# A change to a kernel

A Trainium2 kernel in Tile for eight cores. Each change is traced through the code before it is run; then its result is given, and at the end why.

## The inputs

From the reference program:

~~~python
kernel_name = 'mk_prb_d1_jaxref_r4_b132f3'
~~~

The reference program's inputs, by name, type and shape, before any split over the cores:

~~~text
L0_attn_x: bfloat16 [4, 2048, 256]
L0_attn_Wq: bfloat16 [256, 1024]
L0_attn_bq: bfloat16 [1024]
L0_attn_Wk: bfloat16 [256, 1024]
L0_attn_bk: bfloat16 [1024]
L0_attn_Wv: bfloat16 [256, 1024]
L0_attn_bv: bfloat16 [1024]
L0_attn_Wo: bfloat16 [1024, 256]
L0_attn_bo: bfloat16 [256]
L0_ffn_Wq: bfloat16 [256, 256]
L0_ffn_routers: bfloat16 [255, 256]
L0_ffn_leaf_keys: bfloat16 [256, 256]
L0_ffn_leaf_values: bfloat16 [256, 256]
L0_ffn_Wout_w: bfloat16 [256, 256]
L0_ffn_Wout_b: bfloat16 [256]
~~~

## The kernel

This version passes the check below.

~~~python
import concourse.bass as bass
import concourse.tile as tile
from concourse import mybir
from concourse.libnrt import get_dma_mask_from_physical, logical_to_physical_core_id
BF = mybir.dt.bfloat16
F32 = mybir.dt.float32
ACTF = mybir.ActivationFunctionType
ALU = mybir.AluOpType
EPS_LN = 1e-5
EPS_DEN = 1e-6
E1 = 2.718281828459045
NCH = 8
NARM = 128
GROUPS = [(0, 2), (2, 4), (4, 5), (5, 6), (6, 7), (7, 8)]
def input_shard_spec():
    return {"L0_attn_x": (("core_a", "core_b"), "hbm", None)}
def _peer(arm, rank):
    base = arm.logical - arm.logical % 8
    phys = logical_to_physical_core_id(base + rank, arm.node_id_4)
    return phys % 8, arm.pa.rid, get_dma_mask_from_physical(int(arm) % 128, phys)
def kernel(tc, ins, outs):
    nc = tc.nc
    x = ins["L0_attn_x"]
    out = outs[0]
    outv = out.rearrange("b (h c p) f -> (b h) p c f", h=2, c=NCH, p=128)
    row = lambda b: b.rearrange("(o n) -> o n", o=1)
    with (
        tc.sbuf_pool(name="sb", bufs=1) as sb,
        tc.sbuf_pool(name="wk", bufs=3) as wk,
        tc.manual_schedule(),
    ):
        X = sb.tile([128, NCH, 256], BF, name="X")
        xv = x.rearrange("b (c p) f -> p (b c) f", p=128)
        W = {n: sb.tile([128, 2, 1024], BF, name="W" + n) for n in "kvq"}
        R = {n: sb.tile([128, 1024], BF, name="R" + n) for n in "kv"}
        R["q"] = R["k"]
        brow = {n: sb.tile([1, 1024], BF, name="brow" + n) for n in "kv"}
        brow["q"] = brow["k"]
        Wo = sb.tile([128, 8, 256], BF, name="Wo")
        FWq = sb.tile([128, 2, 256], BF, name="FWq")
        RT_n = sb.tile([128, 2, 256], BF, name="RT_n")
        LV = sb.tile([128, 2, 256], BF, name="LV")
        WO2 = sb.tile([128, 2, 256], BF, name="WO2")
        b1 = sb.tile([128, 256], BF, name="b1")
        b2 = sb.tile([128, 256], BF, name="b2")
        ident = sb.tile([128, 128], BF, name="ident")
        mask = sb.tile([128, 2, 4, 128], BF, name="mask")
        neg1 = sb.tile([128, 1], F32, name="neg1")
        epsln = sb.tile([128, 1], F32, name="epsln")
        junk = sb.tile([128, 1], F32, name="junk")
        Rst = sb.tile([128, 8, 65], BF, name="Rst")
        XN = sb.tile([128, NCH, 256], BF, name="XN")
        Vx = sb.tile([128, NCH, 16, 65], BF, name="Vx")
        nc.sync.dma_start(out=X[:, 0:2, :], in_=xv[:, 0:2, :])
        nc.scalar.dma_start(out=X[:, 2:4, :], in_=xv[:, 2:4, :])
        nc.sync.dma_start(out=X[:, 4:6, :], in_=xv[:, 4:6, :])
        nc.scalar.dma_start(out=X[:, 6:8, :], in_=xv[:, 6:8, :])
        nc.vector.memset(neg1[:], -1.0)
        nc.vector.memset(epsln[:], EPS_LN / (E1 * E1))
        nc.vector.memset(XN[:, :, 0:1], 1.0)
        nc.vector.memset(RT_n[:, 1, :], 0.0)
        nc.scalar.activation(out=junk[:], in_=epsln[:], func=ACTF.Sqrt, bias=epsln[:])
        nc.gpsimd.memset(ident[:], 1.0)
        nc.gpsimd.affine_select(out=ident[:], in_=ident[:], pattern=[[1, 128]], compare_op=ALU.is_equal,
                                fill=0.0, base=0, channel_multiplier=-1)
        kv = lambda w: w.rearrange("(k p) n -> p k n", p=128)
        def load_w(n, eng):
            w, b = ins["L0_attn_W" + n], ins["L0_attn_b" + n]
            eng.dma_start(out=W[n][:], in_=kv(w))
            eng.dma_start(out=R[n][:], in_=w[0:1, :].to_broadcast([128, 1024]))
            eng.dma_start(out=brow[n][:], in_=row(b))
        wkd = ins["L0_attn_Wk"]
        for h in range(2):
            hs = slice(h * 512, (h + 1) * 512)
            nc.sync.dma_start(out=W["k"][:, :, hs], in_=kv(wkd)[:, :, hs])
            nc.sync.dma_start(out=R["k"][:, hs], in_=wkd[0:1, hs].to_broadcast([128, 512]))
            if h == 0:
                nc.sync.dma_start(out=brow["k"][:], in_=row(ins["L0_attn_bk"]))
        rt = ins["L0_ffn_routers"]
        nc.gpsimd.dma_start(out=RT_n[:, 0, :], in_=rt[0:128, :])
        nc.gpsimd.dma_start(out=RT_n[0:127, 1, :], in_=rt[128:255, :])
        nc.gpsimd.dma_start(out=LV[:], in_=kv(ins["L0_ffn_leaf_values"]))
        nc.gpsimd.dma_start(out=WO2[:], in_=kv(ins["L0_ffn_Wout_w"]))
        nc.gpsimd.dma_start(out=FWq[:], in_=kv(ins["L0_ffn_Wq"]))
        nc.gpsimd.memset(Rst[:], 0.0)
        nc.gpsimd.memset(Vx[:, :, :, 64:65], 1.0)
        load_w("v", nc.sync)
        nc.sync.dma_start(out=b1[:], in_=row(ins["L0_attn_bo"]).to_broadcast([128, 256]))
        nc.sync.dma_start(out=b2[:], in_=row(ins["L0_ffn_Wout_b"]).to_broadcast([128, 256]))
        nc.sync.dma_start(out=Wo[:], in_=ins["L0_attn_Wo"].rearrange("(t p) n -> p t n", p=128))
        land = [sb.tile([128, 8, b - a, 256], BF, name=f"land{g}") for g, (a, b) in enumerate(GROUPS)]
        with tc.collective(replica_groups=[list(range(8))],
                           shared_outs=[Rst[:]] + [l[:] for l in land], sems=1 + len(GROUPS)) as cc:
            p8_cm = tc.psum_pool(name="p8", bufs=1)
            p8 = p8_cm.__enter__()
            free = list(range(8))
            held = {}
            def bank(shape, dt, name, at=None, hold=False):
                if at is None:
                    at = free.pop(0)
                    if not hold:
                        free.append(at)
                t = p8.tile(shape, dt, name=name, tag=f"b{at}")
                if hold:
                    held[id(t)] = at
                return t
            xnT = sb.tile([128, 2, 1024], BF, name="xnT")
            st6 = sb.tile([128, NCH, 6], F32, name="st6")
            mv = sb.tile([128, NCH, 2], F32, name="mv")
            rs = sb.tile([128, NCH], F32, name="rs")
            def warm(n):
                pw = bank([128, 512], F32, "warm")
                for i in range(n):
                    nc.tensor.matmul(pw[:, 0:128], lhsT=ident[:], rhs=ident[:], start=True, stop=True)
            def ln_a(h):
                cr = range(4 * h, 4 * h + 4)
                for c in cr:
                    nc.vector.bn_stats(out=st6[:, c, :], in_=X[:, c, :])
                    if c % 4:
                        nc.vector.bn_aggr(out=mv[:, c - 1, :], in_=st6[:, c - 1, :])
                nc.vector.bn_aggr(out=mv[:, 4 * h + 3, :], in_=st6[:, 4 * h + 3, :])
                nc.scalar.activation(out=rs[:, 4 * h:4 * h + 4], in_=mv[:, 4 * h:4 * h + 4, 1], func=ACTF.Sqrt,
                                     bias=epsln[:], scale=1.0 / (E1 * E1))
            def ln_b(h):
                h0 = 4 * h
                nc.vector.reciprocal(rs[:, h0:h0 + 4], rs[:, h0:h0 + 4])
                for c in range(h0, h0 + 4):
                    nc.vector.tensor_scalar(out=XN[:, c, 1:256], in0=X[:, c, 1:256], scalar1=mv[:, c, 0:1],
                                            scalar2=rs[:, c:c + 1], op0=ALU.subtract, op1=ALU.mult)
            def ln_c(q):
                ptx = bank([128, 2, 2, 128], BF, "ptx")
                for ci in range(2):
                    for k in range(2):
                        nc.tensor.transpose(ptx[:, k, ci, :], XN[:, 2 * q + ci, k * 128:(k + 1) * 128], ident[:])
                dst = xnT[:, :, q * 256:(q + 1) * 256]
                src = ptx[:].rearrange("p k c t -> p k (c t)")
                if q >= 2:
                    nc.vector.tensor_copy(dst, src)
                else:
                    nc.scalar.copy(dst, src)
                if q == 1:
                    nc.scalar.activation(out=junk[:], in_=neg1[:], func=ACTF.Exp, bias=neg1[:])
            ff = {}
            G = sb.tile([128, 2, 256], BF, name="G")
            P = sb.tile([128, 2, 256], BF, name="P")
            def transpose_w(src):
                p = bank([128, 2, 2, 128], BF, "pw", hold=True)
                for k in range(2):
                    for m in range(2):
                        nc.tensor.transpose(p[:, k, m, :], src[:, m, k * 128:(k + 1) * 128], ident[:])
                return p
            def evac_w(p, name):
                d = sb.tile([128, 2, 256], BF, name=name)
                nc.scalar.copy(d[:], p[:].rearrange("p k m n -> p k (m n)"))
                free.append(held.pop(id(p)))
                return d
            def prep_w(n, eng, h0=0, h1=1024):
                w = h1 - h0
                eng.tensor_tensor(out=W[n][:, :, h0:h1], in0=W[n][:, :, h0:h1],
                                  in1=R[n][:, h0:h1].unsqueeze(1).to_broadcast([128, 2, w]), op=ALU.subtract)
                eng.tensor_scalar(
                    out=W[n][0:1, 0, h0:h1], in0=brow[n][:, h0:h1], scalar1=0.0 if n == "v" else 1.0, scalar2=E1,
                    op0=ALU.add, op1=ALU.mult)
            fq = sb.tile([128, 2, 256], BF, name="fq")
            f0 = sb.tile([128, 2], F32, name="f0")
            warm(36)
            wtr = [transpose_w(RT_n), transpose_w(LV)]
            warm(8)
            ln_a(0)
            ln_a(1)
            ln_b(0)
            ln_b(1)
            for q in range(4):
                ln_c(q)
                if q == 1:
                    wtr.append(transpose_w(WO2))
            prep_w("k", nc.gpsimd, 0, 256)
            prep_w("k", nc.gpsimd, 256, 512)
            prep_w("k", nc.gpsimd, 512, 1024)
            load_w("q", nc.sync)
            nc.vector.tensor_copy(f0[:], FWq[:, :, 0])
            for k in range(2):
                nc.vector.tensor_scalar(out=fq[:, k, :], in0=FWq[:, k, :], scalar1=f0[:, k:k + 1], scalar2=None,
                                        op0=ALU.subtract)
            prep_w("v", nc.gpsimd)
            prep_w("q", nc.gpsimd)
            bs = sb.tile([128, 256], F32, name="bs")
            nc.gpsimd.tensor_tensor(out=bs[:], in0=b1[:], in1=b2[:], op=ALU.add)
            nc.gpsimd.tensor_scalar_mul(bs[:], bs[:], 1.0 / 128)
            nc.gpsimd.memset(mask[:], 1.0)
            nc.gpsimd.affine_select(out=mask[:], in_=mask[:], pattern=[[0, 2], [0, 4], [1, 128]], compare_op=ALU.is_ge,
                                    fill=0.0, base=0, channel_multiplier=-1)
            cs = lambda c: slice(c * 128, (c + 1) * 128)
            KT = sb.tile([128, 8, 1024], BF, name="KT")
            QT = sb.tile([128, 8, 1024], BF, name="QT")
            def proj(w, dst, t):
                for half in range(2):
                    hs = slice(half * 512, (half + 1) * 512)
                    ps = bank([128, 512], F32, "psj")
                    for k in range(2):
                        nc.tensor.matmul(ps[:], lhsT=w[:, k, t * 128:(t + 1) * 128], rhs=xnT[:, k, hs],
                                         start=(k == 0), stop=(k == 1))
                    e = wk.tile([128, 512], BF, name="e")
                    nc.scalar.activation(out=e[:], in_=ps[:], func=ACTF.Exp, scale=1.0 / E1)
                    nc.vector.scalar_tensor_tensor(out=dst[:, t, hs], in0=e[:], scalar=E1, in1=ps[:],
                                                   op0=ALU.min, op1=ALU.max)
            def ffn_g2():
                pg = bank([128, 2, 256], F32, "pg")
                for cb in range(2):
                    for k in range(2):
                        nc.tensor.matmul(pg[:, cb, :], lhsT=fq[:, k, cb * 128:(cb + 1) * 128], rhs=ff["rtT"][:, k, :],
                                         start=(k == 0), stop=(k == 1))
                nc.vector.tensor_copy(G[:], pg[:])
            lvs = sb.tile([128, 2, 2, 128], BF, name="lvs")
            def ffn_p1():
                pair = ff["lvT"][:].rearrange("p k (n two) -> p k n two", two=2)
                nc.gpsimd.tensor_tensor(out=lvs[:, :, 0, :], in0=pair[:, :, :, 1], in1=pair[:, :, :, 0], op=ALU.add)
                nc.gpsimd.tensor_tensor(out=lvs[:, :, 1, :], in0=pair[:, :, :, 1], in1=pair[:, :, :, 0], op=ALU.subtract)
            def ffn_p2():
                pp = bank([128, 2, 256], F32, "pp")
                for mb in range(2):
                    for k in range(2):
                        nc.tensor.matmul(pp[:, mb, :], lhsT=lvs[:, k, mb, :], rhs=ff["woT"][:, k, :],
                                         start=(k == 0), stop=(k == 1))
                nc.vector.scalar_tensor_tensor(out=P[:, 0, :], in0=pp[:, 0, :], scalar=1.0 / 256, in1=bs[:],
                                               op0=ALU.mult, op1=ALU.add)
                nc.vector.tensor_scalar_mul(P[:, 1, :], pp[:, 1, :], 1.0 / 256)
            T = sb.tile([128, NCH, 128], F32, name="T")
            t7T = sb.tile([128, 1024], BF, name="t7T")
            def gates(h):
                pz = bank([128, 4, 128], F32, "pz")
                for ci in range(4):
                    c = 4 * h + ci
                    for k in range(2):
                        nc.tensor.matmul(pz[:, ci, 0:127], lhsT=xnT[:, k, cs(c)], rhs=G[:, k, 0:127],
                                         start=(k == 0), stop=(k == 1))
                nc.scalar.activation(out=T[:, 4 * h:4 * h + 4, 0:127], in_=pz[:, :, 0:127], func=ACTF.Tanh,
                                     scale=0.5 / E1)
            def gates7(h):
                hs = slice(h * 512, (h + 1) * 512)
                pz = bank([128, 512], F32, "pz7")
                for k in range(2):
                    nc.tensor.matmul(pz[:], lhsT=G[:, k, 127:255], rhs=xnT[:, k, hs], start=(k == 0), stop=(k == 1))
                nc.scalar.activation(out=t7T[:, hs], in_=pz[:], func=ACTF.Tanh, scale=0.5 / E1)
            lp = [sb.tile([128, NCH, 1 << l], BF, name=f"lp{l}") for l in range(8)]
            nc.gpsimd.memset(lp[0][:], 1.0)
            tm = sb.tile([128, NCH, 64], F32, name="tm")
            def tree(l):
                n = 1 << l
                nv = lp[l + 1][:].rearrange("p c (n two) -> p c n two", two=2)
                tl = T[:, :, n - 1:2 * n - 1]
                m = tm[:, :, 0:n]
                nc.gpsimd.tensor_tensor(out=m, in0=tl, in1=lp[l][:], op=ALU.mult)
                nc.gpsimd.tensor_tensor(out=nv[:, :, :, 1], in0=lp[l][:], in1=m, op=ALU.add)
                nc.gpsimd.tensor_tensor(out=nv[:, :, :, 0], in0=lp[l][:], in1=m, op=ALU.subtract)
            lpT = sb.tile([128, 2, 1024], BF, name="lpT")
            def lptr(h):
                hs = slice(h * 512, (h + 1) * 512)
                pl = bank([128, 4, 128], BF, "pl")
                for ci in range(4):
                    nc.tensor.transpose(pl[:, ci, :], lp[7][:, 4 * h + ci, :], ident[:])
                nc.scalar.copy(lpT[:, 0, hs], pl[:].rearrange("p c t -> p (c t)"))
                nc.gpsimd.tensor_tensor(out=lpT[:, 1, hs], in0=t7T[:, hs], in1=lpT[:, 0, hs], op=ALU.mult)
            Sb = sb.tile([128, NCH, 8, 65], BF, name="Sb")
            Sf = [sb.tile([128, 8, 65], F32, name=f"Sf{i}") for i in range(5)]
            KTOK = {}
            def ktr(c):
                ptk = bank([128, 8, 128], BF, "ptk")
                for t in range(8):
                    nc.tensor.transpose(ptk[:, t, :], KT[:, t, cs(c)], ident[:])
                kt = wk.tile([128, 8, 128], BF, name="kt")
                if c in (0, 7):
                    nc.vector.tensor_copy(kt[:], ptk[:])
                else:
                    nc.scalar.copy(kt[:], ptk[:])
                KTOK[c] = kt
            def vproj(c):
                for half in range(2):
                    ps = bank([128, 512], F32, "psv")
                    for k in range(2):
                        nc.tensor.matmul(ps[:], lhsT=xnT[:, k, cs(c)], rhs=W["v"][:, k, half * 512:(half + 1) * 512],
                                         start=(k == 0), stop=(k == 1))
                    vsrc, vdst = ps[:].rearrange("p (h e) -> p h e", e=64), Vx[:, c, 8 * half:8 * half + 8, 0:64]
                    if c in (2, 4, 6):
                        nc.vector.tensor_scalar_mul(vdst, vsrc, 1.0 / E1)
                    else:
                        nc.scalar.mul(vdst, vsrc, 1.0 / E1)
            def state(c):
                kt = KTOK.pop(c)
                for a in range(2):
                    asl = slice(4 * a, 4 * a + 4)
                    ps = bank([128, 4, 65], F32, "pst")
                    for p in range(4):
                        t = 4 * a + p
                        for par in range(2):
                            nc.tensor.matmul(ps[par * 64:(par + 1) * 64, p, :],
                                             lhsT=kt[:, t, par * 64:(par + 1) * 64],
                                             rhs=Vx[:, c, 2 * t + par, :], start=True, stop=True)
                    cur = Sf[c % 5][:, asl] if c < NCH - 1 else Sb[:, c, asl]
                    if c == 0:
                        nc.vector.tensor_copy(cur, ps[:])
                    else:
                        nc.vector.tensor_tensor(out=cur, in0=ps[:], in1=Sf[(c - 1) % 5][:, asl], op=ALU.add)
                if c < NCH - 2:
                    nc.gpsimd.tensor_copy(Sb[:, c, :, :], Sf[c % 5][:])
            def kp(t):
                proj(W["k"], KT, t)
                if t < 3:
                    n_ = ("rtT", "lvT", "woT")[t]
                    ff[n_] = evac_w(wtr[t], n_)
                if t == 4:
                    ffn_g2()
            def tr(*ls):
                for l in ls:
                    tree(l)
            def st2(c):
                state(c)
                state(c + 1)
            def gt(h):
                gates(h)
                gates7(h)
            Q = lambda t: proj(W["q"], QT, t)
            for t in range(7):
                kp(t)
            V, T_ = vproj, ktr
            SP = sb.tile([128, NCH, 8, 65], BF, name="SP")
            def mk_sp(c):
                if c:
                    (nc.vector if c < 3 else nc.gpsimd).tensor_tensor(out=SP[:, c], in0=Sb[:, c - 1], in1=Rst[:], op=ALU.add)
            UL = [(0, 0), (1, 0), (0, 1), (1, 1)] + [(c, g) for c in range(2, NCH) for g in range(2)]
            F = sb.tile([128, NCH, 256], BF, name="F")
            AM, ON, OT, PF = {}, {}, {}, {}
            def scores(u):
                c, g = UL[u]
                pa = [bank([128, 4, 128], F32, "pa", 2 * (u % 2) + i) for i in range(2)]
                for p in range(4):
                    t = 4 * g + p
                    for par in range(2):
                        rows = slice(par * 64, par * 64 + 64)
                        nc.tensor.matmul(pa[par][:, p, :], lhsT=KT[rows, t, cs(c)], rhs=QT[rows, t, cs(c)],
                                         start=True, stop=True)
                am = wk.tile([128, 2, 4, 128], BF, name="am", bufs=4)
                dv = u == 1 or (3 < u < 14 and u % 2 == 0)
                if dv:
                    nc.vector.tensor_tensor(out=am[:, 0], in0=pa[0][:], in1=mask[:, 0], op=ALU.mult)
                for par in range(1 if dv else 0, 2):
                    nc.scalar.copy(am[:, par], pa[par][:])
                    nc.gpsimd.affine_select(out=am[:, par], in_=am[:, par], pattern=[[0, 4], [1, 128]],
                                            compare_op=ALU.is_ge, fill=0.0, base=0, channel_multiplier=-1)
                AM[u] = am
            V(0); kp(7); V(1); V(2); T_(0); gt(0); Q(0); gt(1); ffn_p1(); tr(0, 1, 2, 3, 4, 5, 6); Q(1)
            T_(1); Q(2); st2(0); ffn_p2(); Q(3); T_(2); V(3); Q(4); T_(3); V(4); st2(2); T_(4); V(5); T_(5); Q(5); lptr(0); st2(4); Q(6); lptr(1)
            V(6); T_(6); V(7); T_(7); scores(0); free[:] = [2, 3, 4, 5, 6, 7]; st2(6)
            for arm in tc.SwitchCoreId([mybir.EngineType.Pool], n=NARM):
                r = arm.logical % 8
                if r % 2 == 0:
                    pid, rid, m = _peer(arm, r + 1)
                    cc.remote_dma(Rst[:], Sb[:, NCH - 1, :, :], remote_sem=cc.sems[0], pid=pid,
                                  routing_id=rid, dma_engine_mask=m)
                else:
                    src = logical_to_physical_core_id(arm.logical - 1, arm.node_id_4)
                    m = get_dma_mask_from_physical(src, int(arm) % 128)
                    cc.wait_inc(cc.sems[0], bin(m).count("1"), acquire=[Rst[:]])
            def inter(u, v=None):
                c, g = UL[u]
                first = v is None
                if first:
                    v = [bank([128, 4, 65], F32, "pn", 4 + 2 * (u % 2) + i) for i in range(2)]
                for p in range(4):
                    t = 4 * g + p
                    for par in range(2):
                        rows = slice(par * 64, par * 64 + 64)
                        nc.tensor.matmul(v[par][:, p, :], lhsT=QT[rows, t, cs(c)],
                                         rhs=(SP[rows, c, t, :] if c else Rst[rows, t, :]),
                                         start=first and p == 0, stop=not first and p == 3)
                return v
            def intra(u, v=None):
                c, g = UL[u]
                am = AM.pop(u)
                first = v is None
                if first:
                    v = [bank([128, 4, 65], F32, "pn", 4 + 2 * (u % 2) + i) for i in range(2)]
                for par in range(2):
                    for p in range(4):
                        t = 4 * g + p
                        nc.tensor.matmul(v[par][:, p, :], lhsT=am[:, par, p, :], rhs=Vx[:, c, 2 * t + par, :],
                                         start=first and p == 0, stop=not first and p == 3)
                return v
            def den(u, v, i=0, rden=None):
                c, g = UL[u]
                if rden is None:
                    rden = wk.tile([128, 2, 2, 4], F32, name="rden")
                if g == 0:
                    ON[c] = wk.tile([128, 16, 64], BF, name="On")
                for par in range(2):
                    nc.vector.tensor_scalar_add(rden[:, i, par], v[par][:, :, 64], EPS_DEN * E1 * E1)
                return rden
            def norm(us, vs, rden=None):
                n = len(us)
                if rden is None:
                    rden = den(us[0], vs[0])
                nc.vector.reciprocal(rden[:, 0:n], rden[:, 0:n])
                for i, (u, v) in enumerate(zip(us, vs)):
                    c, g = UL[u]
                    onv = ON[c][:, 8 * g:8 * g + 8, :].rearrange("p (b a) e -> p a b e", a=2)
                    for par in range(2):
                        nc.vector.tensor_tensor(out=onv[:, par], in0=v[par][:, :, 0:64],
                                                in1=rden[:, i, par].unsqueeze(2).to_broadcast([128, 4, 64]), op=ALU.mult)
            def otr(u):
                c, g = UL[u]
                po = bank([128, 4, 128], BF, "po", 1 + u % 2)
                Of = ON[c][:].rearrange("p (t a) e -> p t (a e)", a=2)
                for p in range(4):
                    nc.tensor.transpose(po[:, p, :], Of[:, 4 * g + p, :], ident[:])
                ot = wk.tile([128, 4, 128], BF, name="ot", bufs=5)
                if u % 2 == 0 or u == 2 * NCH - 1:
                    nc.vector.tensor_copy(ot[:], po[:])
                else:
                    nc.scalar.copy(ot[:], po[:])
                OT[(c, g)] = ot
            def outproj(c, last=False):
                pf = bank([128, 256], F32, "pf", {0: 1, NCH - 1: 0}.get(c, 3))
                for k in range(2):
                    nc.tensor.matmul(pf[:], lhsT=lpT[:, k, cs(c)], rhs=P[:, k, :], start=(k == 0), stop=False)
                for g in range(2):
                    if last and g == 0:
                        otr(NU - 1)
                    ot = OT.pop((c, g))
                    for p in range(4):
                        nc.tensor.matmul(pf[:], lhsT=ot[:, p, :], rhs=Wo[:, 4 * g + p, :], start=False,
                                         stop=(g == 1 and p == 3))
                nc.vector.tensor_tensor(out=F[:, c, :], in0=pf[:], in1=X[:, c, :], op=ALU.add)
                send(c)
            def send(c):
                for g, (a, b) in enumerate(GROUPS):
                    if b != c + 1:
                        continue
                    for arm in tc.SwitchCoreId([mybir.EngineType.Pool, mybir.EngineType.SP], n=NARM):
                        r = arm.logical % 8
                        if r:
                            pid, rid, m = _peer(arm, 0)
                            cc.remote_dma(land[g][:, r, :, :], F[:, a:b, :], remote_sem=cc.sems[1 + g],
                                          pid=pid, routing_id=rid, dma_engine_mask=m)
                        else:
                            tot = 0
                            for s in range(1, 8):
                                sp = logical_to_physical_core_id(arm.logical + s, arm.node_id_4)
                                tot += bin(get_dma_mask_from_physical(sp, int(arm) % 128)).count("1")
                            nc.sync.dma_start(out=outv[0, :, a:b, :], in_=F[:, a:b, :])
                            cc.wait_inc(cc.sems[1 + g], tot, acquire=[land[g][:]])
                            for d in range(a, b):
                                nc.sync.dma_start(out=outv[1:8, :, d, :].rearrange("s p f -> p s f"),
                                                  in_=land[g][:, 1:8, d - a, :])
            nc.gpsimd.tensor_copy(Sb[:, NCH - 2, :, :], Sf[(NCH - 2) % 5][:])
            Q(7)
            NU = 2 * NCH
            scores(1)
            mk_sp(1)
            v0 = intra(0)
            scores(2)
            inter(0, v0)
            norm([0], [v0])
            v1 = intra(1)
            inter(1, v1)
            norm([1], [v1])
            scores(3)
            mk_sp(2)
            otr(0)
            va = inter(2)
            intra(2, va)
            norm([2], [va])
            scores(4)
            otr(1)
            vb = inter(3)
            scores(5)
            intra(3, vb)
            norm([3], [vb])
            for k in range(2, NCH):
                ua, ub = 2 * k, 2 * k + 1
                if ub + 1 < NU:
                    scores(ub + 1)
                va = inter(ua)
                vb = inter(ub)
                if k + 1 < NCH:
                    mk_sp(k + 1)
                if ub + 2 < NU:
                    scores(ub + 2)
                otr(ua - 2)
                intra(ua, va)
                if k == NCH - 1:
                    norm([ua], [va])
                    intra(ub, vb)
                    norm([ub], [vb])
                else:
                    rd = den(ua, va)
                    intra(ub, vb)
                    den(ub, vb, 1, rd)
                    norm([ua, ub], [va, vb], rd)
                otr(ub - 2)
                if k == 2:
                    outproj(0)
                outproj(k - 1)
            otr(NU - 2)
            outproj(NCH - 1, last=True)
            p8_cm.__exit__(None, None, None)
~~~

## The check

Each version is built for the chip and then run in the instruction-level simulator with its race detector on. The run must end, and the outputs must be finite and agree with the reference within bounds. A version can fail by a data race, a semaphore race, a deadlock, NaN or inf, wrong values, a read of memory that it has not written, or a refusal by the build. The simulator fills memory that was never written with NaN and refuses most reads of bytes that still belong to an earlier tile. Tile gives a tile its slot at its first write; tiles of one tag take their slots in the order in which the code first writes them, while other ready work may be reordered; a deadlock over slots is found when the kernel is built.

## Change 1, to the kernel above

~~~diff
--- before.py
+++ after.py
@@ -269,7 +269,7 @@
                 for t in range(8):
                     nc.tensor.transpose(ptk[:, t, :], KT[:, t, cs(c)], ident[:])
                 kt = wk.tile([128, 8, 128], BF, name="kt")
-                if c in (0, 7):
+                if c in (0, 2, 4, 5, 6, 7):
                     nc.vector.tensor_copy(kt[:], ptk[:])
                 else:
                     nc.scalar.copy(kt[:], ptk[:])
@@ -281,10 +281,7 @@
                         nc.tensor.matmul(ps[:], lhsT=xnT[:, k, cs(c)], rhs=W["v"][:, k, half * 512:(half + 1) * 512],
                                          start=(k == 0), stop=(k == 1))
                     vsrc, vdst = ps[:].rearrange("p (h e) -> p h e", e=64), Vx[:, c, 8 * half:8 * half + 8, 0:64]
-                    if c in (2, 4, 6):
-                        nc.vector.tensor_scalar_mul(vdst, vsrc, 1.0 / E1)
-                    else:
-                        nc.scalar.mul(vdst, vsrc, 1.0 / E1)
+                    nc.scalar.mul(vdst, vsrc, 1.0 / E1)
             def state(c):
                 kt = KTOK.pop(c)
                 for a in range(2):
@@ -331,6 +328,8 @@
             F = sb.tile([128, NCH, 256], BF, name="F")
             AM, ON, OT, PF = {}, {}, {}, {}
             def scores(u):
+                maskit(u, scores_mm(u))
+            def scores_mm(u):
                 c, g = UL[u]
                 pa = [bank([128, 4, 128], F32, "pa", 2 * (u % 2) + i) for i in range(2)]
                 for p in range(4):
@@ -339,18 +338,20 @@
                         rows = slice(par * 64, par * 64 + 64)
                         nc.tensor.matmul(pa[par][:, p, :], lhsT=KT[rows, t, cs(c)], rhs=QT[rows, t, cs(c)],
                                          start=True, stop=True)
+                return pa
+            def maskit(u, pa):
                 am = wk.tile([128, 2, 4, 128], BF, name="am", bufs=4)
                 dv = u == 1 or (3 < u < 14 and u % 2 == 0)
                 if dv:
                     nc.vector.tensor_tensor(out=am[:, 0], in0=pa[0][:], in1=mask[:, 0], op=ALU.mult)
-                for par in range(1 if dv else 0, 2):
+                for par in (1,) if dv else (1, 0):
                     nc.scalar.copy(am[:, par], pa[par][:])
                     nc.gpsimd.affine_select(out=am[:, par], in_=am[:, par], pattern=[[0, 4], [1, 128]],
                                             compare_op=ALU.is_ge, fill=0.0, base=0, channel_multiplier=-1)
                 AM[u] = am
             V(0); kp(7); V(1); V(2); T_(0); gt(0); Q(0); gt(1); ffn_p1(); tr(0, 1, 2, 3, 4, 5, 6); Q(1)
             T_(1); Q(2); st2(0); ffn_p2(); Q(3); T_(2); V(3); Q(4); T_(3); V(4); st2(2); T_(4); V(5); T_(5); Q(5); lptr(0); st2(4); Q(6); lptr(1)
-            V(6); T_(6); V(7); T_(7); scores(0); free[:] = [2, 3, 4, 5, 6, 7]; st2(6)
+            V(6); T_(6); V(7); T_(7); scores(0); pa1 = scores_mm(1); free[:] = [4, 5, 6, 7]; st2(6); maskit(1, pa1)
             for arm in tc.SwitchCoreId([mybir.EngineType.Pool], n=NARM):
                 r = arm.logical % 8
                 if r % 2 == 0:
@@ -365,7 +366,7 @@
                 c, g = UL[u]
                 first = v is None
                 if first:
-                    v = [bank([128, 4, 65], F32, "pn", 4 + 2 * (u % 2) + i) for i in range(2)]
+                    v = [bank([128, 4, 65], F32, "pn", 4 + 2 * ((u + 1) % 2) + i) for i in range(2)]
                 for p in range(4):
                     t = 4 * g + p
                     for par in range(2):
@@ -379,7 +380,7 @@
                 am = AM.pop(u)
                 first = v is None
                 if first:
-                    v = [bank([128, 4, 65], F32, "pn", 4 + 2 * (u % 2) + i) for i in range(2)]
+                    v = [bank([128, 4, 65], F32, "pn", 4 + 2 * ((u + 1) % 2) + i) for i in range(2)]
                 for par in range(2):
                     for p in range(4):
                         t = 4 * g + p
@@ -404,11 +405,16 @@
                     c, g = UL[u]
                     onv = ON[c][:, 8 * g:8 * g + 8, :].rearrange("p (b a) e -> p a b e", a=2)
                     for par in range(2):
-                        nc.vector.tensor_tensor(out=onv[:, par], in0=v[par][:, :, 0:64],
-                                                in1=rden[:, i, par].unsqueeze(2).to_broadcast([128, 4, 64]), op=ALU.mult)
+                        def tt(i=i, par=par, v=v, onv=onv):
+                            nc.vector.tensor_tensor(out=onv[:, par], in0=v[par][:, :, 0:64],
+                                                    in1=rden[:, i, par].unsqueeze(2).to_broadcast([128, 4, 64]),
+                                                    op=ALU.mult)
+                        if i == 1 and par == 1:
+                            return tt
+                        tt()
             def otr(u):
                 c, g = UL[u]
-                po = bank([128, 4, 128], BF, "po", 1 + u % 2)
+                po = bank([128, 4, 128], BF, "po", 1 - u % 2)
                 Of = ON[c][:].rearrange("p (t a) e -> p t (a e)", a=2)
                 for p in range(4):
                     nc.tensor.transpose(po[:, p, :], Of[:, 4 * g + p, :], ident[:])
@@ -419,7 +425,7 @@
                     nc.scalar.copy(ot[:], po[:])
                 OT[(c, g)] = ot
             def outproj(c, last=False):
-                pf = bank([128, 256], F32, "pf", {0: 1, NCH - 1: 0}.get(c, 3))
+                pf = bank([128, 256], F32, "pf", {0: 1, NCH - 1: 2}.get(c, 3))
                 for k in range(2):
                     nc.tensor.matmul(pf[:], lhsT=lpT[:, k, cs(c)], rhs=P[:, k, :], start=(k == 0), stop=False)
                 for g in range(2):
@@ -454,14 +460,13 @@
             nc.gpsimd.tensor_copy(Sb[:, NCH - 2, :, :], Sf[(NCH - 2) % 5][:])
             Q(7)
             NU = 2 * NCH
-            scores(1)
             mk_sp(1)
             v0 = intra(0)
-            scores(2)
+            v1 = intra(1)
             inter(0, v0)
             norm([0], [v0])
-            v1 = intra(1)
             inter(1, v1)
+            scores(2)
             norm([1], [v1])
             scores(3)
             mk_sp(2)
@@ -480,26 +485,29 @@
                 if ub + 1 < NU:
                     scores(ub + 1)
                 va = inter(ua)
+                if ub + 2 < NU:
+                    scores(ub + 2)
                 vb = inter(ub)
                 if k + 1 < NCH:
                     mk_sp(k + 1)
-                if ub + 2 < NU:
-                    scores(ub + 2)
+                intra(ua, va)
                 otr(ua - 2)
-                intra(ua, va)
                 if k == NCH - 1:
                     norm([ua], [va])
                     intra(ub, vb)
                     norm([ub], [vb])
+                    fin = None
                 else:
                     rd = den(ua, va)
                     intra(ub, vb)
                     den(ub, vb, 1, rd)
-                    norm([ua, ub], [va, vb], rd)
+                    fin = norm([ua, ub], [va, vb], rd)
                 otr(ub - 2)
                 if k == 2:
                     outproj(0)
                 outproj(k - 1)
+                if fin:
+                    fin()
             otr(NU - 2)
             outproj(NCH - 1, last=True)
             p8_cm.__exit__(None, None, None)
~~~

### Trace

1. The hunks, in order.
 - `ktr`: for c = 2, 4, 5, 6 the evacuation of `ptk` moves from ScalarE to VectorE.
 - `vproj`: all evacuations go to ScalarE.
 - `scores` is split into `scores_mm` (banks `2*(u%2)+i`) and `maskit`, and the non-dv order of `par` becomes (1, 0).
 - The `V(6)...` line issues `scores_mm(1)` early, sets `free` to [4, 5, 6, 7], and runs `maskit(1, pa1)` after `st2(6)`.
 - `inter` and `intra`: even u takes banks 6, 7 and odd u takes 4, 5.
 - `norm` may return its last multiply unexecuted.
 - `otr` uses bank 1 for even u and 0 for odd u.
 - `outproj(7)` moves to bank 2.
 - The prologue and the k loop are reordered, and `fin()` runs after `outproj(k - 1)`.

2. Operands. `nc.vector.tensor_copy(kt[:], ptk[:])` reads bf16 from PSUM and writes SBUF. The Trainium skill's PSUM page lets VectorE read any dtype at element alignment, and the write is not to PSUM. `nc.scalar.mul` already had this form for c = 0, 1, 3, 5, 7. No GpSimd operand is in PSUM: `affine_select` works on `am`. All are legal.

3. Do the new engines leave bytes of `Vx` or `kt` unwritten? `vdst` is still `Vx[:, c, 8*half:8*half+8, 0:64]` for both halves, and column 64 comes from the early memset. `kt` is written whole. The `kt` rotation (3 buffers) keeps its order: T_(6), T_(7), then `state(6)`, `state(7)`. `KTOK` holds at most two here.

4. Early banks. At `scores(0)`, banks 0 and 1 are taken explicitly; `scores_mm(1)` takes 2 and 3. Could a rotating tile in 0 to 3 still have later readers? Every `psj`, `psv`, `ptk`, `pst`, `pl` tile has its evacuation written inside the function that creates it. The three held tiles were released by `evac_w` at t = 0, 1, 2. None is open.
 `free[:] = [4, 5, 6, 7]` then gives `state(6)` banks 4 and 5 and `state(7)` banks 6 and 7, so `pa1` is not displaced before `maskit(1, pa1)` reads it. `Q(7)` next takes 4 and 5, whose `pst` tiles have been read by the adds into Sf and Sb. The early hold on 2 and 3 is sound.

5. The deferred mask for u = 1: `dv` is true, so VectorE writes `am[:, 0]` from bank 2 and `mask[:, 0]`, which Pool built long before. ScalarE then copies bank 3 and Pool selects in place. `AM[1]` is set before `intra(1)`. Both halves are written.

6. Prologue by hand.
 - `intra(0)`: banks 6, 7 (`pst` of state(7) consumed).
 - `intra(1)`: banks 4, 5 (`psj` of Q(7) consumed).
 - `inter(0, v0)` adds to 6, 7; `norm([0])` reads them.
 - `inter(1, v1)` adds to 4, 5.
 - `scores(2)` in 0, 1; `norm([1])`; `scores(3)` in 2, 3.
 - `otr(0)` bank 1, where `scores(2)` was already masked.
 - `inter(2)` in 6, 7 after `norm([0])`.
 - `scores(4)` in 0, 1; `otr(1)` bank 0 after that.
 - `inter(3)` in 4, 5 after `norm([1])`; `scores(5)` in 2, 3.
 Each bank's previous tile has its last reader written earlier, so in-order queues form no cycle over slots.

7. Are two open accumulation groups harmful, `v0` and `v1` at once? They occupy four different banks, and the PSUM page confines what `first_mm` clears to its own bank. Within a bank, `start=first and p == 0` clears once; p = 1 to 3 find clear bits on disjoint columns and overwrite; the second function adds with start False. No partial sum is lost. The two row halves of `inter` go to different banks through `v[par]`.

8. Data before use there: `inter(0)` reads `Rst` after the wait in the SwitchCoreId block, and `inter(1)` reads `SP[:, 1]`, written by `mk_sp(1)` above. `intra(1)` needs only `AM[1]` and `Vx`. Moving `maskit(1)` ahead of the Pool block makes Pool wait only on local work, so no cycle between cores arises.

9. Loop trip k = 2 (ua = 4, ub = 5). `scores(6)` 0, 1; `inter(4)` 6, 7; `scores(7)` 2, 3; `inter(5)` 4, 5; `intra(4)`; `otr(2)` bank 1 after `scores(6)` is masked; `den`, `intra(5)`, `den`; `otr(3)` bank 0; `outproj(0)` bank 1 after the copy of `otr(2)`; `outproj(1)` bank 3 after `scores(7)` is masked. `am` live: 4, 5, 6, 7, exactly four; the slot for 7 is that of 3, freed by `intra(3)`.
 `ot` live before `outproj(0)`: four of five.

10. Does `fin` leave something unwritten or overwritten? For ub odd it reads `v[1]`, bank 5, and `rden[:, 1, 1]`, and writes half of `ON[k]` for g = 1. Its defaults bind i, par, v and onv; `rden` is that call's own variable. Between, only banks 0, 1 and 3 are claimed. `ON[k]` is first read for g = 1 by `otr(ub)` in the next trip, after `fin()`. Bank 5 is next claimed by `inter(ub + 2)`, also after. With `bufs=3`, `On` and `rden` advance by one per trip, so neither slot is reclaimed before `fin`.

11. Middle trip k = 5 (ua = 10): `scores(12)` 0, 1 follows `otr(7)` in bank 0, and `scores(13)` 2, 3 follows `outproj(3)` in 3. `mk_sp(6)` still precedes `inter(12)`. Consistent.

12. Last trip k = 7: `norm([14], [va])` and `norm([15], [vb])` each have i = 0 only, so the early return never fires and all four multiplies run; `fin = None`. `otr(14)` is bank 1. `outproj(7)` opens `pf` in bank 2, free since `scores(15)`, and inside it `otr(15)` takes bank 0. The open `pf` group is not touched, which the swapped constant was needed for.

13. Remote sends and `cc.sems` keep their order c = 0 to 7, since `outproj` is called in the same order.

14. Weighing: no fault was found. The riskiest new access is the deferred multiply reading bank 5; it closes because `fin()` precedes the next trip's `inter(ub)` and `otr(ub - 2)`. The forecast is a pass.

Verdict before the run: it passes the check (chance of passing: 90 in 100).

### Result

The version passed the check.

## Why change 1 passed

A near version deadlocked:

~~~text
concourse.bass_interp.DeadlockException: Deadlock detected!
Tile po_2709 (needed by I-2710, InstMatmult from kernel.py::420) is waiting for a slot of tag 'b0' of pool 'p8' (bufs=1); all of that tag's slots are held by pf_2706.
If the tiles on a line above must be live at the same time, raise bufs= for their tag or give some of them another tag.
Core 0, ins I-2711, InstMatmult from kernel.py::420 deadlocked waiting for instruction I-2710, InstMatmult from kernel.py::420 to start in instruction I-2711
Core 0, ins I-2712, InstMatmult from kernel.py::420 deadlocked waiting for instruction I-2710, InstMatmult from kernel.py::420 to start in instruction I-2712
[cut]
~~~

From that version to this one:

~~~diff
--- before.py
+++ after.py
@@ -426,5 +426,5 @@
                 OT[(c, g)] = ot
             def outproj(c, last=False):
-                pf = bank([128, 256], F32, "pf", {0: 1, NCH - 1: 0}.get(c, 3))
+                pf = bank([128, 256], F32, "pf", {0: 1, NCH - 1: 2}.get(c, 3))
                 for k in range(2):
                     nc.tensor.matmul(pf[:], lhsT=lpT[:, k, cs(c)], rhs=P[:, k, :], start=(k == 0), stop=False)
~~~

Rule, from the code and the message: every bank tag `b0` to `b7` of pool `p8` has one slot (`bufs=1`), held until the tile's last access.

The place most easily broken is the last output projection. `outproj(NCH - 1, last=True)` opens `pf`, then calls `otr(NU - 1)` before the matmuls that finish `pf` and the add that reads it. For u = 15, `otr` now takes bank `1 - u % 2` = 0. The line that keeps it right is `{0: 1, NCH - 1: 2}.get(c, 3)`: `pf` sits in bank 2, last used by `scores(15)`, whose reads were written in trip k = 6. `po` finds bank 0 free after the copy of `otr(13)`.

The near version left `NCH - 1: 0`. There `pf` held b0 while `po` needed it, and `pf` could not end without the `ot` copied from `po`. The message names that pair: `po_2709` waits for a slot of tag 'b0', "held by pf_2706". Before the change, `1 + u % 2` put that `po` in bank 2 and `pf` in bank 0, so the same constant was safe. The build finds this, so no program would reach a chip.

The trace in hindsight. The forecast was right. Step 12 decided it: `pf` in bank 2, `otr(15)` in bank 0, "which the swapped constant was needed for"; the near version's deadlock confirms that.

Step 8 is false in "reads `Rst` after the wait in the SwitchCoreId block": `cc.wait_inc` there executes nothing by default. `acquire=[Rst[:]]` holds later accesses to `Rst`, announced only in the odd arms; the conclusion stands. Step 4 is false in a detail: banks 4 and 5 hold the `pst` tiles of `state(6)`, whose adds go to `Sf[1]` alone, while the adds into `Sb` read banks 6 and 7, of `state(7)`. The tiles are read before `Q(7)` either way.

The other recounts agree: four live `am`, four `ot`, and banks 0, 1 and 3 claimed before `fin()`. The pass settles, for the simulator, the doubts over the early hold of banks 2 and 3 and the deferred multiply.

To carry over. When a change renumbers fixed PSUM banks with one slot per tag, check each function that opens a tile and calls another allocator before closing it, especially on the last iteration: the two must not share a bank.
